# A change to a kernel

A Trainium2 kernel in raw Bass for eight cores. Each change is traced through the code before it is run; then its result is given, and at the end why.

## The inputs

The reference program's inputs, by name, type and shape, before any split over the cores:

~~~text
x: float32 [32, 128, 128]
ctx_1024: float32 [32, 128, 128]
mask_BxSxS2_ik1: int32 [32, 128, 128]
L0_attn_phazor_init_re: float32 [128]
L0_attn_phazor_init_im: float32 [128]
L0_attn_phazor_angle: float32 [128]
L0_attn_ln_minus_ln_phazor_abs: float32 [128]
L0_attn_last_conv_re: float32 [128]
L0_attn_last_conv_im: float32 [128]
L0_attn_ln_phazor_scale: float32 [128]
L0_xattn_Wq: float32 [128, 128]
L0_xattn_bq: float32 [128]
L0_xattn_Wk: float32 [128, 128]
L0_xattn_bk: float32 [128]
L0_xattn_Wv: float32 [128, 128]
L0_xattn_bv: float32 [128]
L0_xattn_Wo: float32 [128, 128]
L0_xattn_bo: float32 [128]
L0_ffn_w_gate: float32 [352, 128]
L0_ffn_w_up: float32 [352, 128]
L0_ffn_w_down: float32 [128, 352]
~~~

## The kernel

This version passes the check below. Parts that the changes do not touch are left out, as marked.

~~~python
from contextlib import ExitStack
import numpy as np
import concourse.bass as bass
from concourse import mybir
F32 = mybir.dt.float32
BF16 = mybir.dt.bfloat16
I32 = mybir.dt.int32
ALU = mybir.AluOpType
ACT = mybir.ActivationFunctionType
AX_X = mybir.AxisListType.X
CORES = 8
P = 128
BATCH = 32
B = BATCH // CORES
S = 128
D = 128
H = 16
DK = D // H
G = 4
NG = H // G
F = 352
NT = -(-F // P)
FT = [(c, min(P, F - c)) for c in range(0, F, P)]
WCOLS = 2 * NT * P + F
BLOCK = 16
NX, NB, NW = D // BLOCK, F // BLOCK, WCOLS // BLOCK
EPS = 1e-5
# ... lines 28 to 33 stand in the diff
TWO_PI = 6.283185307179586
TURN = 6.283185
ROUND = 1.5 * 2.0 ** 23
# ... lines 37 to 39 left out
Q_GATHERS = ((0, 1), (1, 2), (2, B))
# ... lines 41 to 43 left out
STEPS = S + 1
PAR = 7
EARLY = PAR + STEPS + P
LATE = 4 * D + 3 + D + H
def build_decoder(nc, x, early, late, ctx, mask, wf, out):
    with ExitStack() as stack:
        def sb(name, shape, dt=F32):
            return stack.enter_context(nc.sbuf_tensor(name, shape, dt))
        def each(name, shape, dt=F32):
            return [sb(f"{name}{b}", shape, dt) for b in range(B)]
        def sem(name):
            return stack.enter_context(nc.semaphore(name))
        bank = [stack.enter_context(nc.psum_tensor(f"bank{i}", [P, 512], F32)) for i in range(8)]
        X = sb("X", [P, B, D])
        EARLY_SB = sb("EARLY_SB", [P, EARLY])
        LATE_SB = sb("LATE_SB", [P, LATE])
        CTXT = sb("CTXT", [P, B * S])
# ... lines 61 to 64 left out
        IF = EARLY_SB[:, PAR + STEPS:EARLY]
        WT = LATE_SB[:, 0:4 * D].rearrange("p (j d) -> p j d", j=4)
# ... lines 67 to 87 left out
        ST1, ST2, ST3 = (each(f"ST{i}_", [P, 6]) for i in (1, 2, 3))
        MV1, MV2, MV3 = (each(f"MV{i}_", [P, 2]) for i in (1, 2, 3))
        VE1, VE2, VE3 = (each(f"VE{i}_", [P, 1]) for i in (1, 2, 3))
        RS1, RS2, RS3 = (each(f"RS{i}_", [P, 1]) for i in (1, 2, 3))
        XN1 = each("XN1_", [P, D])
        U = each("U", [P, 2, S])
        W = each("W", [P, 2, S])
        M = each("M", [P, 2, S])
        X1 = each("X1_", [P, D])
        X1B = each("X1B", [P, D])
        XN2 = each("XN2_", [P, D])
        XT = each("XT", [P, S])
        QPARTS = sb("QPARTS", [P, 3, B * S], BF16)
        KPARTS = sb("KPARTS", [P, 3, B * S], BF16)
        QS = sb("QS", [P, HL, B * S], BF16)
        KS = sb("KS", [P, HL, B * S], BF16)
        BQK = sb("BQK", [P, 2])
        VZ = sb("VZ", [P, B, H, 32])
        MB = sb("MB", [P, B * S], BF16)
        NM = each("NM", [P, H])
        MS = each("MS", [P, MROWS, H], BF16)
        MT = each("MT", [MROWS * H, S], BF16)
        PT = [[[sb(f"PT{i}_{r}{e}", [P, G * S]) for e in range(2)] for r in range(2)] for i in range(2)]
        OT = each("OT", [P, 2 * S])
        RZ = each("RZ", [P, H])
# ... lines 113 to 119 stand in the diff
        GG = each("GG", [P, F])
        HH = each("HH", [P, F])
        HQ = each("HQ", [P, F])
        HQT = each("HQT", [P, NT, S])
        OUT = each("OUT", [P, D])
        WFQ = sb("WFQ", [P, WCOLS])
        WGU = sb("WGU", [P, 2, F])
        WD = sb("WD", [P, NT, D])
        class Fp4:
            def __init__(self, name, width):
                n = width // BLOCK
                self.n = n
                self.max, self.nudged, self.minus_scale, self.inv = (
                    sb(f"{name}_{part}", [P, n]) for part in ("max", "nudged", "minus_scale", "inv"))
# ... lines 134 to 137 left out
        q_x = [Fp4(f"q_x{b}", D) for b in range(B)]
        q_h = [Fp4(f"q_h{b}", F) for b in range(B)]
# ... lines 140 to 148 left out
        warmed = sem("warmed")
        act_table = sem("act_table")
# ... lines 151 to 157 stand in the diff
        k_done, v_done, q_done = sem("k_done"), sem("v_done"), sem("q_done")
        kp1_ready, kp2_ready, kp3_ready = (sem(f"k{n}_ready") for n in ("p1", "p2", "p3"))
# ... lines 160 to 168 left out
        s_done, max_done, m1_ready, m2_ready = (sem(n) for n in ("s_done", "max_done", "m1_ready", "m2_ready"))
        mT_done, mt_ready = sem("mT_done"), sem("mt_ready")
        st_done, exp_done, pv_done, ot_ready, oT_done = (
            sem(n) for n in ("st_done", "exp_done", "pv_done", "ot_ready", "oT_done"))
        rz_ready, on_ready, onT_done, ont_ready = (sem(n) for n in ("rz_ready", "on_ready", "onT_done", "ont_ready"))
        x2_done, x2_ready = sem("x2_done"), sem("x2_ready")
# ... lines 175 to 187 stand in the diff
        xn1T_ps, x1_ps, xT_ps = bank[5][:, 0:S], bank[6][:, 0:D], bank[7][:, 0:S]
# ... lines 189 to 197 stand in the diff
        def half(e):
            return slice(e * TILE, (e + 1) * TILE)
# ... lines 200 to 205 left out
        def _(sp):
            def load(dst, src, arrived):
                sp.dma_start(dst, src).then_inc(arrived, 16)
            def gather_k(c):
                part = K_PARTS[c]
                sp.wait_ge(ks_clear, 1)
                sp.wait_ge((kp1_ready, kp2_ready, kp3_ready)[part], 1)
                sp.dma_start(KS[c:P:DK, :, :], KPARTS[:, part, :]).then_inc(ks_in, 16)
            def gather_q(n, c):
                part, (first, end) = Q_PARTS[c], Q_GATHERS[n]
                cols = slice(first * S, end * S)
                sp.wait_ge(qs_clear, 1)
# ... lines 218 to 224 stand in the diff
            load(CTXT[:], ctx, ctx_in)
            load(LATE_SB[:], late, late_in)
            load(MI[:], mask, mask_in)
            load(X[:, 2:B, :], x[:, 2:B, :], x_in[2])
# ... lines 229 to 255 left out
            sp.wait_ge(out_stored, 16 * B)
        @block.gpsimd
        def _(pool):
# ... lines 259 to 268 left out
            def carry_decay():
                pool.wait_ge(carry_steps, 2)
                pool.tensor_tensor(carry[:], carry_sum[:], mag[:], ALU.mult).then_inc(carry_ready, 1)
            def bias_o(b):
                pool.wait_ge(x1_ready, b + 1)
                pool.wait_ge(late_in, 16)
                pool.tensor_tensor(X1B[b][:], X1[b][:], BO, ALU.add).then_inc(x1b_ready, 1)
# ... lines 276 to 295 left out
            parts = [(0, NT * P), (NT * P, 2 * NT * P), (2 * NT * P, WCOLS)]
            def weights(j, step):
                c0, c1 = parts[j]
                w, n0, n1 = slice(c0, c1), c0 // BLOCK, c1 // BLOCK
                n = n1 - n0
                if step == 0:
                    pool.wait_ge(w_inv, 1)
                    pool.tensor_tensor(blocks(q_w.norm[:, w]), blocks(WF[:, w]), spread(q_w.inv[:, n0:n1], n),
                                       ALU.mult).then_inc(w_norm, 1)
                elif step == 1:
                    pool.wait_ge(w_magic, j + 1)
                    pool.tensor_tensor(q_w.sum[:, w], q_w.norm[:, w], q_w.magic[:, w], ALU.add).then_inc(w_sum, 1)
                elif step == 2:
                    pool.wait_ge(w_sum, j + 1)
                    pool.tensor_tensor(q_w.grid[:, w], q_w.magic[:, w], q_w.sum[:, w], ALU.subtract)\
                        .then_inc(w_grid, 1)
                else:
                    pool.wait_ge(w_grid, j + 1)
                    pool.wait_ge(w_scale, 1)
# ... lines 315 to 335 stand in the diff
            power1(1)
            clear_v(0)
# ... lines 338 to 379 left out
        def _(act):
# ... lines 381 to 386 left out
            def decay_powers():
                act.wait_ge(decay_steps, 1)
                act.activation(col[:, 2:3], col[:, 1:2], ACT.Exp).then_inc(act_table, 1)
                act.activation(mag[:], steps[:, 1:STEPS], ACT.Exp, scale=col[:, 1:2]).then_inc(act_table, 1)
# ... lines 391 to 396 left out
            def identity():
                act.activation(IB[:], IF, ACT.Identity).then_inc(ib_ready, 1)
            def minus_identity():
                act.activation(minus_IB[:], IF, ACT.Identity, scale=-1.0).then_inc(ni_ready, 1)
            def first_x():
                act.dma_start(X[:, 0:1, :], x[:, 0:1, :]).then_inc(x_in[0], 16)
            def forward_terms():
                act.wait_ge(act_table, 4)
                act.wait_ge(gate_steps, 2)
                act.activation(ab_tmp[:], wave[:, :, 0:S], ACT.Identity, scale=GC[:, 1:2]).then_inc(forward_steps, 1)
# ... lines 407 to 411 left out
            def take_bias():
                act.wait_ge(bias_done, 1)
                act.activation(BQK[:], bias_ps, ACT.Identity).then_inc(bias_ready, 1)
            def keys():
                act.wait_ge(k_done, 1)
                act.wait_ge(bias_ready, 1)
                act.activation(KPARTS[:, 0, :], k_ps, ACT.Identity, bias=bk).then_inc(kp1_ready, 1)
            def values():
# ... lines 420 to 423 left out
                for e in range(2):
                    act.activation(vz[:, :, e, DK * e:DK * (e + 1)], v[:, :, e, :], ACT.Identity).then_inc(v_ready, 1)
            def selector():
                act.wait_ge(late_in, 16)
                act.activation(SEL[:], heads[0:MROWS * H], ACT.Identity).then_inc(sel_ready, 1)
            def keys_second():
                act.wait_ge(k_less, 1)
                act.activation(KPARTS[:, 1, :], k_ps, ACT.Identity, bias=bk).then_inc(kp2_ready, 1)
            def keys_third():
                act.wait_ge(k_less, 2)
                act.activation(KPARTS[:, 2, :], k_ps, ACT.Identity, bias=bk).then_inc(kp3_ready, 1)
            def take_x1(b):
                act.wait_ge(stat2, b + 1)
                act.activation(X1[b][:], x1_ps, ACT.Identity).then_inc(x1_ready, 1)
            def take_xT(b):
                act.wait_ge(xT_done, b + 1)
                act.activation(XT[b][:], xT_ps, ACT.Identity).then_inc(xt_ready, 1)
            def take_q(b):
                act.wait_ge(q_done, b + 1)
                act.activation(QPARTS[:, 0, row(b)], q_ps, ACT.Identity, bias=bq).then_inc(qp1_ready, 1)
            def second_q(b):
                act.wait_ge(q_less, 2 * b + 1)
                act.activation(QPARTS[:, 1, row(b)], q_ps, ACT.Identity, bias=bq).then_inc(qp2_ready, 1)
            def third_q(b):
                act.wait_ge(q_less, 2 * b + 2)
# ... lines 449 to 458 stand in the diff
                act.activation(MT[b][:], mT_ps, ACT.Identity).then_inc(mt_ready, 1)
            def exps(b, r, e):
# ... lines 461 to 463 left out
                act.activation(PT[b % 2][r][e][:], bank[2 + e][:], ACT.Exp, scale=SCALE).then_inc(exp_done, 1)
            def take_o(b):
                act.wait_ge(pv_done, b + 1)
                act.activation(OT[b][:], pv_ps, ACT.Identity).then_inc(ot_ready, 1)
            def take_on(b):
# ... lines 469 to 487 stand in the diff
                act.wait_ge(w_norm, j + 1)
# ... lines 489 to 501 stand in the diff
            decay_powers()
            identity()
# ... lines 504 to 543 left out
            weights_abs(2)
            exps(1, 0, 0)
            exps(1, 0, 1)
            take_on(0)
            take_x2(0)
            exps(1, 1, 0)
            exps(1, 1, 1)
            take_mT(2)
            take_o(1)
# ... lines 553 to 558 stand in the diff
            absolute_x(0)
            take_weights()
            take_mT(3)
            take_o(2)
# ... lines 563 to 568 stand in the diff
            exps(3, 1, 1)
            take_x2(2)
            gate(0)
# ... lines 572 to 577 stand in the diff
            take_x2(3)
            take_xq(2)
# ... lines 580 to 582 left out
            take_out(0)
# ... lines 584 to 588 left out
            take_out(1)
            take_h(2)
# ... lines 591 to 597 stand in the diff
                dve.wait_ge(early_in, 16)
                dve.scalar_tensor_tensor(col[:, 3:4], par[:, 4:5], 1.0 / TWO_PI, par[:, 6:7], ALU.mult, ALU.mult)\
                    .then_inc(turn_steps, 1)
            def whole_turns():
                dve.wait_ge(turn_steps, 1)
                dve.tensor_scalar(col[:, 4:5], col[:, 3:4], ROUND, ROUND, ALU.add, ALU.subtract).then_inc(turn_steps, 1)
            def part_turns():
                dve.wait_ge(turn_steps, 2)
                dve.tensor_tensor(col[:, 5:6], col[:, 3:4], col[:, 4:5], ALU.subtract).then_inc(turn_steps, 1)
            def angles():
                dve.wait_ge(turn_steps, 3)
                dve.tensor_scalar(ang[:, 0, :], steps, col[:, 5:6], 0.25, ALU.mult, ALU.add).then_inc(turn_steps, 1)
                dve.tensor_scalar(ang[:, 1, :], steps, col[:, 5:6], None, ALU.mult).then_inc(turn_steps, 1)
            def whole_angles():
                dve.wait_ge(turn_steps, 5)
                dve.tensor_scalar(rnd[:], ang[:], ROUND, ROUND, ALU.add, ALU.subtract).then_inc(turn_steps, 1)
            def part_angles():
                dve.wait_ge(turn_steps, 6)
                dve.tensor_tensor(ang[:], ang[:], rnd[:], ALU.subtract).then_inc(turn_steps, 1)
# ... lines 617 to 620 left out
            def decays():
                dve.wait_ge(act_table, 2)
                dve.tensor_scalar(DECAY[:], steps[:, 0:S].unsqueeze(1).broadcast_to([P, 2, S]), 1.0, col[:, 2:3],
                                  ALU.min, ALU.mult).then_inc(decay_steps, 1)
            def phazor_gate():
                dve.wait_ge(act_table, 2)
                dve.tensor_scalar(col[:, 6:7], col[:, 2:3], -1.0, 1.0, ALU.mult, ALU.add).then_inc(gate_steps, 1)
            def gate_factors():
                dve.wait_ge(gate_steps, 1)
                dve.tensor_scalar(GC[:], par[:, 0:4], col[:, 6:7], None, ALU.mult).then_inc(gate_steps, 1)
            cos, sin = wave[:, 0, :], wave[:, 1, :]
            def forward_cos():
                dve.wait_ge(forward_steps, 1)
                dve.scalar_tensor_tensor(AB[:, 0, :], cos[:, 0:S], GC[:, 0:1], ab_tmp[:, 1, :],
                                         ALU.mult, ALU.subtract).then_inc(ab_ready, 1)
            def forward_sin():
                dve.wait_ge(forward_steps, 1)
                dve.scalar_tensor_tensor(AB[:, 1, :], sin[:, 0:S], GC[:, 0:1], ab_tmp[:, 0, :],
                                         ALU.mult, ALU.add).then_inc(ab_ready, 1)
            def carry_cos():
                dve.wait_ge(carry_steps, 1)
                dve.scalar_tensor_tensor(carry_sum[:], cos[:, 1:STEPS], GC[:, 2:3], carry_tmp[:],
                                         ALU.mult, ALU.subtract).then_inc(carry_steps, 1)
# ... lines 644 to 646 left out
            def add_eps(b, mv, ve, mv_done, ve_done):
                dve.wait_ge(mv_done, b + 1)
                dve.tensor_scalar(ve[b][:], mv[b][:, 1:2], EPS, None, ALU.add).then_inc(ve_done, 1)
            def stats1(b):
                dve.wait_ge(x_in[min(b, 2)], 16)
                dve.bn_stats(ST1[b][:], X[:, b, :]).then_inc(stat1, 1)
# ... lines 653 to 656 left out
            def stats2(b):
                dve.wait_ge(x1_done, b + 1)
                dve.bn_stats(ST2[b][:], x1_ps).then_inc(stat2, 1)
            def aggregate2(b):
                aggregate(b, ST2, MV2, stat2, mv2)
# ... lines 662 to 669 stand in the diff
                add_eps(b, MV3, VE3, mv3, ve3)
            def norm1(b):
                dve.wait_ge(rs1, b + 1)
                dve.tensor_scalar(XN1[b][:], X[:, b, :], MV1[b][:, 0:1], RS1[b][:], ALU.subtract, ALU.mult)\
                    .then_inc(xn1_ready, 1)
            def turn_back(b):
                dve.wait_ge(xn1T_done, b + 1)
                dve.wait_ge(act_table, 4)
                dve.tensor_tensor(U[b][:], xn1T_ps.unsqueeze(1).broadcast_to([P, 2, S]), wave[:, :, 0:S],
                                  ALU.mult).then_inc(u_ready, 1)
            def scan(b):
                dve.wait_ge(u_ready, b + 1)
                dve.wait_ge(decay_steps, 2)
                dve.tensor_tensor_scan(W[b][:].rearrange("p c s -> p (c s)"), DECAY[:].rearrange("p c s -> p (c s)"),
                                       U[b][:].rearrange("p c s -> p (c s)"), 0.0, ALU.mult, ALU.add)\
                    .then_inc(w_ready, 1)
            def turn_forward(b):
                dve.wait_ge(w_ready, b + 1)
                dve.wait_ge(ab_ready, 2)
                dve.tensor_tensor(M[b][:], W[b][:], AB[:], ALU.mult).then_inc(m_ready, 1)
# ... lines 690 to 699 left out
            def weights_inverse():
                dve.wait_ge(w_nudged, 1)
                dve.reciprocal(q_w.inv[:], q_w.nudged[:]).then_inc(w_inv, 1)
# ... lines 703 to 708 left out
            def maxima(b, r, e):
                dve.wait_ge(s_done, 2 * b + r + 1)
                dve.tensor_reduce(NM[b][:, 2 * G * r + e:2 * G * (r + 1):2],
                                  bank[e][:].rearrange("p (j k) -> p j k", j=G),
                                  AX_X, ALU.max).then_inc(max_done, 1)
            def max_first(b):
                dve.wait_ge(max_done, NG * (b + 1))
                dve.tensor_scalar(MS[b][:, 0, :], NM[b][:], -1.0, None, ALU.mult).then_inc(m1_ready, 1)
            def max_second(b):
                dve.wait_ge(m1_ready, b + 1)
                dve.scalar_tensor_tensor(MS[b][:, 1, :], NM[b][:], -1.0, MS[b][:, 0, :], ALU.mult, ALU.subtract)\
# ... lines 720 to 726 left out
            def normalise(b):
                dve.wait_ge(rz_ready, b + 1)
                dve.tensor_tensor(ON[b][:].rearrange("p (t e d) -> p t e d", e=2, d=DK),
                                  o[:, :, 0:16].rearrange("p t (e d) -> p t e d", e=2),
                                  RZ[b][:].rearrange("p (t e) -> p t e", e=2).unsqueeze(3)
                                  .broadcast_to([P, H // 2, 2, DK]), ALU.mult).then_inc(on_ready, 1)
            def norm2(b):
                dve.wait_ge(rs2, b + 1)
# ... lines 735 to 784 stand in the diff
            exponent()
            part_turns()
# ... lines 787 to 863 left out
            stats3(0)
            aggregate3(0)
            max_first(2)
            max_second(2)
# ... lines 868 to 874 stand in the diff
            maxima(3, 1, 0)
            maxima(3, 1, 1)
            quantise_x(0, 1)
            quantise_x(0, 2)
# ... lines 879 to 891 stand in the diff
            quantise_x(1, 1)
            quantise_x(1, 2)
# ... lines 894 to 899 stand in the diff
            eps3(2)
            gated(0)
            hidden(0)
# ... lines 903 to 909 stand in the diff
            quantise_x(2, 2)
            normalise(3)
            quantise_x(2, 3)
            gated(1)
            quantise_x(2, 4)
# ... lines 915 to 928 stand in the diff
            gated(2)
            quantise_x(3, 2)
            hidden(2)
            quantise_x(3, 3)
            quantise_h(2, 0)
# ... lines 934 to 945 stand in the diff
            quantise_h(3, 1)
            quantise_h(3, 2)
# ... lines 948 to 954 stand in the diff
                if when == 'queries turned':
                    pe.wait_ge(xt_ready, b)
                if when == 'weights taken':
                    pe.wait_ge(xt_ready, B)
                    pe.wait_ge(wd_ready, NT)
                if when == 'scores done':
                    pe.wait_ge(exp_done, NG * B)
                spare = bank[7] if when in ('queries turned', 'weights taken') else bank[2]
# ... lines 963 to 965 left out
            def turn_x(b):
# ... lines 967 to 970 left out
                pe.transpose(xn1T_ps, XN1[b][:], IF).then_inc(xn1T_done, 1)
# ... lines 972 to 983 left out
            def turn_x2(b):
# ... lines 985 to 987 left out
                pe.transpose(xT_ps, XN2[b][:], IF).then_inc(xT_done, 1)
            def by_half(dst, w, src):
                for e in range(2):
                    mm = pe.matmul(dst[half(e), :], w[:, e:P:2], src, start=True, stop=True)
                return mm
            def order_bias():
                pe.wait_ge(late_in, 16)
                by_half(bias_ps, IF, LATE_SB[:, 4 * D:4 * D + 2]).then_inc(bias_done, 1)
# ... lines 996 to 1001 left out
            def less_q(b, part):
                pe.wait_ge((qp1_ready, qp2_ready)[part], b + 1)
                pe.matmul(q_ps, minus_IB[:], QPARTS[:, part, row(b)], start=False, stop=True,
                          skip_group_check=True).then_inc(q_less, 1)
            def less_k(part):
                pe.wait_ge((kp1_ready, kp2_ready)[part], 1)
                pe.wait_ge(ni_ready, 1)
                pe.matmul(k_ps, minus_IB[:], KPARTS[:, part, :], start=False, stop=True,
                          skip_group_check=True).then_inc(k_less, 1)
# ... lines 1011 to 1014 left out
            def project_v():
                for b in range(B):
                    mm = pe.matmul(v_ps[:, row(b)], CTXT[:, row(b)], WT[:, 2, :], start=True, stop=True)
                mm.then_inc(v_done, 1)
            def scores(b, r):
# ... lines 1020 to 1037 left out
                for j in range(G):
                    for e in range(2):
                        mm = pe.matmul(bank[e][:, j * S:(j + 1) * S], QS[half(e), G * r + j, row(b)],
# ... lines 1041 to 1050 left out
            def scores_T(b, r):
                n = 2 * b + r
                for e in range(2):
                    if n >= 1:
                        pe.wait_ge(exp_done, 2 * n - 1 + e)
# ... lines 1056 to 1062 left out
            def less_max(b, r):
# ... lines 1064 to 1066 left out
                for e in range(2):
                    for j in range(G):
                        h = 2 * (G * r + j) + e
                        mm = pe.matmul(bank[2 + e][:, j * S:(j + 1) * S],
                                       SEL[:, h:h + 1].broadcast_to([MROWS * H, S]), MT[b][:],
                                       start=False, stop=(j == G - 1), skip_group_check=True)
                mm.then_inc(st_done, 1)
            def weigh_v(b, r):
                pe.wait_ge(exp_done, NG * b + 2 * r + 2)
                if r == 0 and b == 0:
                    pe.wait_ge(qp3_ready, B)
                elif r == 0:
                    pe.wait_ge(x2_ready, b)
                for e in range(2):
                    for t in range(4):
                        h = 8 * r + 2 * t + e
                        mm = pe.matmul(pv_ps[32 * t:32 * (t + 1), r * S:(r + 1) * S], VZ[:, b, h, :],
                                       PT[b % 2][r][e][:, t * S:(t + 1) * S], start=(e == 0), stop=(e == 1),
                                       skip_group_check=True, tile_position=(0, 32 * t))
                if r == 1:
                    mm.then_inc(pv_done, 1)
            def turn_o(b):
                pe.wait_ge(ot_ready, b + 1)
                for r in range(2):
                    mm = pe.transpose(oT_ps[:, r * S:(r + 1) * S], OT[b][:, r * S:(r + 1) * S], IF)
                mm.then_inc(oT_done, 1)
            def turn_on(b):
                pe.wait_ge(on_ready, b + 1)
                pe.transpose(onT_ps, ON[b][:], IF).then_inc(onT_done, 1)
            def project_o(b):
                pe.wait_ge(x1b_ready, b + 1)
                pe.wait_ge(ont_ready, b + 1)
                pe.matmul(x2_ps, IF, X1B[b][:], start=True, stop=False, skip_group_check=True)
                pe.matmul(x2_ps, ONT[b][:], WT[:, 3, :], start=False, stop=True, skip_group_check=True)\
                    .then_inc(x2_done, 1)
            def turn_weights():
                pe.wait_ge(u_ready, B)
# ... lines 1104 to 1147 stand in the diff
            keep_warm(4, 'start')
            turn_x(1)
# ... lines 1150 to 1252 left out
            down(0)
# ... lines 1254 to 1260 left out
            down(1)
            keep_warm(2, 'scores done')
            turn_h(2)
            keep_warm(3, 'scores done')
            down(2)
# ... lines 1266 to 1272 stand in the diff
           L0_ffn_w_gate, L0_ffn_w_up, L0_ffn_w_down):
    import concourse.bacc as bacc
# ... lines 1275 to 1277 left out
    for j, v in enumerate((L0_attn_phazor_init_re, L0_attn_phazor_init_im, L0_attn_last_conv_re,
# ... lines 1279 to 1284 left out
    by_dim = np.arange(D).reshape(H, DK).T.reshape(-1)
    for j, w in enumerate((arr(L0_xattn_Wq)[by_dim], arr(L0_xattn_Wk)[by_dim], L0_xattn_Wv, L0_xattn_Wo)):
        late[:, j * D:(j + 1) * D] = arr(w).T
    late[:, 4 * D] = arr(L0_xattn_bq)[by_dim]
    late[:, 4 * D + 1] = arr(L0_xattn_bk)[by_dim]
    late[:, 4 * D + 2] = arr(L0_xattn_bv)
# ... lines 1291 to 1293 left out
    for side, w in enumerate((L0_ffn_w_gate, L0_ffn_w_up)):
        for j, (c, rows) in enumerate(FT):
            at = (side * NT + j) * P
# ... lines 1297 to 1302 left out
    for c in range(CORES):
        rows = slice(c * B, (c + 1) * B)
# ... lines 1305 to 1316 left out
~~~

## The check

Each version is built for the chip and then run in the instruction-level simulator with its race detector on. The run must end, and the outputs must be finite and agree with the reference within bounds. A version can fail by a data race, a semaphore race, a deadlock, NaN or inf, wrong values, a read of memory that it has not written, or a refusal by the build. The simulator fills memory that was never written with NaN and refuses most reads of bytes that still belong to an earlier tile.

## Change 1, to the kernel above

~~~diff
--- before.py
+++ after.py
@@ -28,6 +28,7 @@
 SCALE = DK ** -0.5
 MASKED = -float(2 ** 60)
 TINY_SCALE = 1e-12
+TURNED = (0, 1, 2)
 TIE_DOWN = 1.0 + 2.0 ** -22
 MAGIC_UNIT = 2.0 ** 22
 LEAST_MAGIC = MAGIC_UNIT * (1.0 + 2.0 ** -7)
@@ -113,7 +114,7 @@
         ON = each("ON", [P, D])
         ONT = each("ONT", [P, S])
         X2 = each("X2_", [P, D])
-        XN3 = each("XN3_", [P, D])
+        XC = each("XC", [P, D])
         XQ = each("XQ", [P, D])
         XQT = each("XQT", [P, S])
         SG = each("SG", [P, F])
@@ -151,7 +152,8 @@
         ab_ready, carry_ready = sem("ab_ready"), sem("carry_ready")
         stat1, mv1, ve1, rs1, xn1_ready = (sem(n) for n in ("stat1", "mv1", "ve1", "rs1", "xn1_ready"))
         stat2, mv2, ve2, rs2, xn2_ready = (sem(n) for n in ("stat2", "mv2", "ve2", "rs2", "xn2_ready"))
-        stat3, mv3, ve3, rs3, xn3_ready = (sem(n) for n in ("stat3", "mv3", "ve3", "rs3", "xn3_ready"))
+        stat3, mv3, ve3, rs3 = (sem(n) for n in ("stat3", "mv3", "ve3", "rs3"))
+        xc_ready = [sem(f"xc_ready{b}") for b in range(B)]
         xn1T_done, u_ready, w_ready, m_ready = (sem(n) for n in ("xn1T_done", "u_ready", "w_ready", "m_ready"))
         x1_done, x1_ready, x1b_ready = sem("x1_done"), sem("x1_ready"), sem("x1b_ready")
         xT_done, xt_ready = sem("xT_done"), sem("xt_ready")
@@ -175,13 +177,16 @@
         w_max, w_nudged, w_scale, w_inv, w_norm, w_abs, w_magic, w_sum, w_grid, wfq_ready = (
             sem(f"w_{n}") for n in ("max", "nudged", "scale", "inv", "norm", "abs", "magic", "sum", "grid", "q_ready"))
         wT_done, wgu_ready, wd_ready = sem("wT_done"), sem("wgu_ready"), sem("wd_ready")
+        x_scaled, h_scaled = ([sem(f"{n}_scaled{b}") for b in range(B)] for n in "xh")
         x_stage = [sem(f"x_stage{b}") for b in range(B)]
         h_stage = [sem(f"h_stage{b}") for b in range(B)]
         xq_ready, hq_ready = ([sem(f"{n}q_ready{b}") for b in range(B)] for n in "xh")
         xqT_done, xqt_ready = sem("xqT_done"), sem("xqt_ready")
+        gate_done = sem("gate_done")
         gu_done, sg_ready, gg_ready, hh_ready = sem("gu_done"), sem("sg_ready"), sem("gg_ready"), sem("hh_ready")
         hT_done, hqt_ready = sem("hT_done"), sem("hqt_ready")
         down_done, out_ready = sem("down_done"), sem("out_ready")
+        last_hqt_ready, last_out_ready = sem("last_hqt_ready"), sem("last_out_ready")
         out_stored = sem("out_stored")
         k_ps, v_ps = bank[0][:], bank[1][:]
         q_ps, bias_ps = bank[4][:, 0:S], bank[4][:, S:S + 2]
@@ -189,9 +194,11 @@
         mT_ps = bank[6][0:MROWS * H, 384:384 + S // 2].bitcast(BF16)
         pv_ps, oT_ps = bank[4][:, 0:2 * S], bank[4][:, 2 * S:4 * S]
         onT_ps, x2_ps = bank[4][:, 0:S], bank[4][:, S:2 * S]
-        gate_ps, xqT_ps = bank[5][:, 0:F], bank[5][:, F:F + S]
-        up_ps = bank[6][:, 0:F]
-        hT_ps, down_ps = bank[7][:, 0:NT * S], bank[7][:, NT * S:NT * S + D]
+        gate_ps, xqT_ps = ([bank[i][:, c] for i in (5, 5, 5, 3)] for c in (slice(0, F), slice(F, F + S)))
+        up_ps = [bank[i][:, 0:F] for i in (6, 6, 6, 1)]
+        hT_ps = [[bank[i][:, c:c + S] for i, c in at] for at in
+                 [((7, 0), (7, S), (7, 2 * S))] * (B - 1) + [((0, 0), (0, S), (1, 0))]]
+        down_ps = [bank[7][:, NT * S:NT * S + D]] * (B - 1) + [bank[6][:, 0:D]]
         def row(b):
             return slice(b * S, (b + 1) * S)
         bq, bk = BQK[:, 0:1], BQK[:, 1:2]
@@ -218,7 +225,10 @@
                 sp.wait_ge((qp1_ready, qp2_ready, qp3_ready)[part], end)
                 sp.dma_start(QS[c:P:DK, :, cols], QPARTS[:, part, cols]).then_inc(qs_in[n], 16)
             def store(b):
-                sp.wait_ge(out_ready, b + 1)
+                if b < B - 1:
+                    sp.wait_ge(out_ready, b + 1)
+                else:
+                    sp.wait_ge(last_out_ready, 1)
                 sp.dma_start(out[b], OUT[b][:]).then_inc(out_stored, 16)
             load(EARLY_SB[:], early, early_in)
             load(X[:, 1:2, :], x[:, 1:2, :], x_in[1])
@@ -315,21 +325,22 @@
                     pool.tensor_tensor(blocks(WFQ[:, w]), blocks(q_w.grid[:, w]), spread(q_w.minus_scale[:, n0:n1], n),
                                        ALU.mult).then_inc(wfq_ready, 1)
             def divide(q, stage, src):
-                pool.wait_ge(stage, 4)
+                pool.wait_ge(stage, 3)
                 pool.tensor_tensor(blocks(q.norm[:]), blocks(src[:]), spread(q.inv[:], q.n), ALU.mult)\
                     .then_inc(stage, 1)
-            def rescale(q, stage, dst, dst_ready):
-                pool.wait_ge(stage, 8)
+            def rescale(q, stage, scaled, dst, dst_ready):
+                pool.wait_ge(stage, 7)
+                pool.wait_ge(scaled, 1)
                 pool.tensor_tensor(blocks(dst[:]), blocks(q.grid[:]), spread(q.minus_scale[:], q.n), ALU.mult)\
                     .then_inc(dst_ready, 1)
             def divide_x(b):
-                divide(q_x[b], x_stage[b], XN3[b])
+                divide(q_x[b], x_stage[b], XC[b])
             def rescale_x(b):
-                rescale(q_x[b], x_stage[b], XQ[b], xq_ready[b])
+                rescale(q_x[b], x_stage[b], x_scaled[b], XQ[b], xq_ready[b])
             def divide_h(b):
                 divide(q_h[b], h_stage[b], HH[b])
             def rescale_h(b):
-                rescale(q_h[b], h_stage[b], HQ[b], hq_ready[b])
+                rescale(q_h[b], h_stage[b], h_scaled[b], HQ[b], hq_ready[b])
             pool.wait_ge(pool_const, 2)
             clear_q()
             power1(0)
@@ -449,10 +460,10 @@
                 act.activation(QPARTS[:, 2, row(b)], q_ps, ACT.Identity, bias=bq).then_inc(qp3_ready, 1)
             def take_weights():
                 act.wait_ge(wT_done, 1)
-                act.activation(WGU[:, 0, :], gate_ps, ACT.Identity).then_inc(wgu_ready, 1)
-                act.activation(WGU[:, 1, :], up_ps, ACT.Identity).then_inc(wgu_ready, 1)
+                act.activation(WGU[:, 0, :], gate_ps[0], ACT.Identity).then_inc(wgu_ready, 1)
+                act.activation(WGU[:, 1, :], up_ps[0], ACT.Identity).then_inc(wgu_ready, 1)
                 for j, (c, rows) in enumerate(FT):
-                    act.activation(WD[0:rows, j, :], hT_ps[0:rows, j * D:(j + 1) * D], ACT.Identity)\
+                    act.activation(WD[0:rows, j, :], hT_ps[0][j][0:rows, :], ACT.Identity)\
                         .then_inc(wd_ready, 1)
             def take_mT(b):
                 act.wait_ge(mT_done, b + 1)
@@ -469,19 +480,24 @@
                 act.wait_ge(onT_done, b + 1)
                 act.activation(ONT[b][:], onT_ps, ACT.Identity, bias=bv).then_inc(ont_ready, 1)
             def take_x2(b):
-                act.wait_ge(x2_done, b + 1)
+                act.wait_ge(stat3, b + 1)
                 act.activation(X2[b][:], x2_ps, ACT.Identity).then_inc(x2_ready, 1)
+            def turned(b):
+                act.wait_ge(mv3, b + 1)
+                act.wait_ge(x2_ready, b + 1)
+                act.activation(XC[b][:], X2[b][:], ACT.Identity, bias=MV3[b][:, 0:1], scale=-1.0)\
+                    .then_inc(xc_ready[b], 1)
             def take_xq(b):
                 act.wait_ge(xqT_done, b + 1)
-                act.activation(XQT[b][:], xqT_ps, ACT.Identity).then_inc(xqt_ready, 1)
+                act.activation(XQT[b][:], xqT_ps[b], ACT.Identity).then_inc(xqt_ready, 1)
             def gate(b):
-                act.wait_ge(gu_done, b + 1)
-                act.activation(SG[b][:], gate_ps, ACT.Tanh, scale=0.5).then_inc(sg_ready, 1)
+                act.wait_ge(gate_done, b + 1)
+                act.activation(SG[b][:], gate_ps[b], ACT.Tanh, scale=0.5).then_inc(sg_ready, 1)
             def absolute_x(b):
-                act.wait_ge(x_stage[b], 5)
+                act.wait_ge(x_stage[b], 4)
                 act.activation(q_x[b].magic[:], q_x[b].norm[:], ACT.Abs, scale=MAGIC_UNIT).then_inc(x_stage[b], 1)
             def absolute_h(b):
-                act.wait_ge(h_stage[b], 5)
+                act.wait_ge(h_stage[b], 4)
                 act.activation(q_h[b].magic[:], q_h[b].norm[:], ACT.Abs, scale=MAGIC_UNIT).then_inc(h_stage[b], 1)
             def weights_abs(j):
                 w = slice(j * NT * P, min((j + 1) * NT * P, WCOLS))
@@ -489,13 +505,15 @@
                 act.activation(q_w.magic[:, w], q_w.norm[:, w], ACT.Abs, scale=MAGIC_UNIT).then_inc(w_abs, 1)
             def take_h(b):
                 act.wait_ge(hT_done, b + 1)
-                act.activation(HQT[b][:, 0:NT - 1, :], hT_ps[:, 0:(NT - 1) * S], ACT.Identity).then_inc(hqt_ready, 1)
+                i = 7 if b < B - 1 else 0
+                act.activation(HQT[b][:, 0:NT - 1, :], bank[i][:, 0:(NT - 1) * S], ACT.Identity).then_inc(hqt_ready, 1)
                 rows = FT[-1][1]
-                act.activation(HQT[b][0:rows, NT - 1, :], hT_ps[0:rows, (NT - 1) * S:NT * S], ACT.Identity)\
-                    .then_inc(hqt_ready, 1)
+                if b < B - 1:
+                    act.activation(HQT[b][0:rows, NT - 1, :], hT_ps[b][NT - 1][0:rows, :], ACT.Identity)\
+                        .then_inc(hqt_ready, 1)
             def take_out(b):
                 act.wait_ge(down_done, b + 1)
-                act.activation(OUT[b][:], down_ps, ACT.Identity).then_inc(out_ready, 1)
+                act.activation(OUT[b][:], down_ps[b], ACT.Identity).then_inc(out_ready, 1)
             first_x()
             preload()
             decay()
@@ -553,6 +571,7 @@
             exps(2, 0, 0)
             exps(2, 0, 1)
             take_on(1)
+            turned(0)
             exps(2, 1, 0)
             take_x2(1)
             exps(2, 1, 1)
@@ -563,6 +582,7 @@
             exps(3, 0, 0)
             exps(3, 0, 1)
             take_on(2)
+            turned(1)
             absolute_x(1)
             take_xq(0)
             exps(3, 1, 0)
@@ -572,6 +592,7 @@
             take_o(3)
             take_xq(1)
             gate(1)
+            turned(2)
             absolute_x(2)
             take_on(3)
             absolute_h(0)
@@ -591,7 +612,6 @@
             absolute_h(3)
             take_out(2)
             take_h(3)
-            take_out(3)
         @block.vector
         def _(dve):
             def turns():
@@ -662,8 +682,8 @@
             def eps2(b):
                 add_eps(b, MV2, VE2, mv2, ve2)
             def stats3(b):
-                dve.wait_ge(x2_ready, b + 1)
-                dve.bn_stats(ST3[b][:], X2[b][:]).then_inc(stat3, 1)
+                dve.wait_ge(x2_done, b + 1)
+                dve.bn_stats(ST3[b][:], x2_ps).then_inc(stat3, 1)
             def aggregate3(b):
                 aggregate(b, ST3, MV3, stat3, mv3)
             def eps3(b):
@@ -735,50 +755,69 @@
                 dve.wait_ge(x1_ready, b + 1)
                 dve.tensor_scalar(XN2[b][:], X1[b][:], MV2[b][:, 0:1], RS2[b][:], ALU.subtract, ALU.mult)\
                     .then_inc(xn2_ready, 1)
-            def norm3(b):
-                dve.wait_ge(rs3, b + 1)
-                dve.tensor_scalar(XN3[b][:], X2[b][:], MV3[b][:, 0:1], RS3[b][:], ALU.subtract, ALU.mult)\
-                    .then_inc(xn3_ready, 1)
-            def quantise(step, q, stage, src, src_ready, b, dst, dst_ready, times=1.0):
+            def centred(b):
+                dve.wait_ge(mv3, b + 1)
+                dve.wait_ge(x2_ready, b + 1)
+                dve.tensor_scalar(XC[b][:], X2[b][:], MV3[b][:, 0:1], None, ALU.subtract).then_inc(xc_ready[b], 1)
+            def quantise(step, q, stage, src, src_ready, scaled, dst, dst_ready, least):
                 if step == 0:
-                    dve.wait_ge(src_ready, b + 1)
+                    dve.wait_ge(*src_ready)
                     dve.tensor_reduce(q.max[:], blocks(src[:]), AX_X, ALU.max, apply_absolute_value=True)\
                         .then_inc(stage, 1)
                 elif step == 1:
                     dve.wait_ge(stage, 1)
-                    dve.tensor_scalar(q.nudged[:], q.max[:], TIE_DOWN / 6.0, times * TINY_SCALE, ALU.mult, ALU.max)\
+                    dve.tensor_scalar(q.nudged[:], q.max[:], TIE_DOWN / 6.0, least, ALU.mult, ALU.max)\
                         .then_inc(stage, 1)
-                    dve.tensor_scalar(q.minus_scale[:], q.max[:], -1.0 / (6.0 * times), -TINY_SCALE,
-                                      ALU.mult, ALU.min).then_inc(stage, 1)
                 elif step == 2:
-                    dve.wait_ge(stage, 3)
+                    dve.wait_ge(stage, 2)
                     dve.reciprocal(q.inv[:], q.nudged[:]).then_inc(stage, 1)
                 elif step == 3:
-                    dve.wait_ge(stage, 4)
+                    dve.wait_ge(stage, 3)
                     dve.tensor_tensor(blocks(q.norm[:]), blocks(src[:]), spread(q.inv[:], q.n), ALU.mult)\
                         .then_inc(stage, 1)
                 elif step == 4:
-                    dve.wait_ge(stage, 6)
+                    dve.wait_ge(stage, 5)
                     dve.scalar_tensor_tensor(q.sum[:], q.magic[:], LEAST_MAGIC, q.norm[:], ALU.max, ALU.add)\
                         .then_inc(stage, 1)
                 elif step == 5:
-                    dve.wait_ge(stage, 7)
+                    dve.wait_ge(stage, 6)
                     dve.scalar_tensor_tensor(q.grid[:], q.magic[:], LEAST_MAGIC, q.sum[:], ALU.max, ALU.subtract)\
                         .then_inc(stage, 1)
                 else:
-                    dve.wait_ge(stage, 8)
+                    dve.wait_ge(stage, 7)
+                    dve.wait_ge(scaled, 1)
                     dve.tensor_tensor(blocks(dst[:]), blocks(q.grid[:]), spread(q.minus_scale[:], q.n), ALU.mult)\
                         .then_inc(dst_ready, 1)
             def quantise_x(b, step):
-                quantise(step, q_x[b], x_stage[b], XN3[b], xn3_ready, b, XQ[b], xq_ready[b])
+                quantise(step, q_x[b], x_stage[b], XC[b], (xc_ready[b], 1), x_scaled[b], XQ[b], xq_ready[b],
+                         TINY_SCALE * EPS ** 0.5)
+            def scale_x(b):
+                dve.wait_ge(x_stage[b], 1)
+                dve.wait_ge(rs3, b + 1)
+                dve.tensor_scalar(q_x[b].minus_scale[:], q_x[b].max[:], RS3[b][:],
+                                  1.0 / 6.0 if b in TURNED else -1.0 / 6.0, ALU.mult, ALU.mult).then_inc(x_scaled[b], 1)
             def gated(b):
                 dve.wait_ge(sg_ready, b + 1)
-                dve.scalar_tensor_tensor(GG[b][:], SG[b][:], 1.0, gate_ps, ALU.add, ALU.mult).then_inc(gg_ready, 1)
+                dve.scalar_tensor_tensor(GG[b][:], SG[b][:], 1.0, gate_ps[b], ALU.add, ALU.mult).then_inc(gg_ready, 1)
             def hidden(b):
                 dve.wait_ge(gg_ready, b + 1)
-                dve.tensor_tensor(HH[b][:], GG[b][:], up_ps, ALU.mult).then_inc(hh_ready, 1)
+                dve.wait_ge(gu_done, b + 1)
+                dve.tensor_tensor(HH[b][:], GG[b][:], up_ps[b], ALU.mult).then_inc(hh_ready, 1)
             def quantise_h(b, step):
-                quantise(step, q_h[b], h_stage[b], HH[b], hh_ready, b, HQ[b], hq_ready[b], 2.0)
+                quantise(step, q_h[b], h_stage[b], HH[b], (hh_ready, b + 1), h_scaled[b], HQ[b], hq_ready[b],
+                         2.0 * TINY_SCALE)
+            def scale_h(b):
+                dve.wait_ge(h_stage[b], 1)
+                dve.tensor_scalar(q_h[b].minus_scale[:], q_h[b].max[:], -1.0 / 12.0, -TINY_SCALE, ALU.mult, ALU.min)\
+                    .then_inc(h_scaled[b], 1)
+            def take_last_h():
+                dve.wait_ge(hT_done, B)
+                rows = FT[-1][1]
+                dve.tensor_copy(HQT[B - 1][0:rows, NT - 1, :], hT_ps[B - 1][NT - 1][0:rows, :])\
+                    .then_inc(last_hqt_ready, 1)
+            def last_out():
+                dve.wait_ge(down_done, B)
+                dve.tensor_tensor(OUT[B - 1][:], down_ps[B - 1], X2[B - 1][:], ALU.add).then_inc(last_out_ready, 1)
             clear_k()
             turns()
             whole_turns()
@@ -868,7 +907,6 @@
             eps3(0)
             maxima(3, 0, 0)
             maxima(3, 0, 1)
-            norm3(0)
             invert_sums(1)
             normalise(1)
             quantise_x(0, 0)
@@ -879,13 +917,13 @@
             quantise_x(0, 3)
             max_first(3)
             max_second(3)
+            stats3(1)
             quantise_x(0, 4)
-            stats3(1)
             quantise_x(0, 5)
+            scale_x(0)
             quantise_x(0, 6)
             aggregate3(1)
             eps3(1)
-            norm3(1)
             invert_sums(2)
             normalise(2)
             quantise_x(1, 0)
@@ -894,6 +932,7 @@
             quantise_x(1, 3)
             quantise_x(1, 4)
             quantise_x(1, 5)
+            scale_x(1)
             quantise_x(1, 6)
             stats3(2)
             aggregate3(2)
@@ -903,7 +942,6 @@
             quantise_h(0, 0)
             invert_sums(3)
             quantise_h(0, 1)
-            norm3(2)
             quantise_h(0, 2)
             quantise_x(2, 0)
             quantise_x(2, 1)
@@ -915,14 +953,16 @@
             hidden(1)
             quantise_x(2, 5)
             quantise_h(0, 4)
+            scale_x(2)
             quantise_x(2, 6)
+            scale_h(0)
             quantise_h(0, 5)
             stats3(3)
             aggregate3(3)
             eps3(3)
             quantise_h(1, 0)
             quantise_h(1, 1)
-            norm3(3)
+            centred(3)
             quantise_h(1, 2)
             quantise_x(3, 0)
             quantise_x(3, 1)
@@ -934,12 +974,15 @@
             quantise_x(3, 4)
             quantise_x(3, 5)
             quantise_h(2, 1)
+            scale_x(3)
             quantise_x(3, 6)
             quantise_h(1, 4)
             quantise_h(2, 2)
+            scale_h(1)
             quantise_h(1, 5)
             gated(3)
             quantise_h(2, 4)
+            scale_h(2)
             quantise_h(2, 5)
             hidden(3)
             quantise_h(3, 0)
@@ -948,7 +991,10 @@
             quantise_h(3, 3)
             quantise_h(3, 4)
             quantise_h(3, 5)
+            scale_h(3)
             quantise_h(3, 6)
+            take_last_h()
+            last_out()
         @block.tensor
         def _(pe):
             def keep_warm(n, when, b=0):
@@ -1104,44 +1150,62 @@
                 pe.wait_ge(x1_ready, B)
                 pe.wait_ge(xt_ready, B)
                 pe.wait_ge(wfq_ready, 3)
-                for side, dst in enumerate((gate_ps, up_ps)):
+                for side, dst in enumerate((gate_ps[0], up_ps[0])):
                     for j, (c, rows) in enumerate(FT):
                         at = (side * NT + j) * P
                         pe.transpose(dst[:, c:c + rows], WFQ[0:rows, at:at + P], IF[0:rows, 0:rows])
                 for j, (c, rows) in enumerate(FT):
                     at = 2 * NT * P + c
-                    mm = pe.transpose(hT_ps[0:rows, j * D:(j + 1) * D], WFQ[:, at:at + rows], IF)
+                    mm = pe.transpose(hT_ps[0][j][0:rows, :], WFQ[:, at:at + rows], IF)
                 mm.then_inc(wT_done, 1)
             def turn_xq(b):
                 pe.wait_ge(xq_ready[b], 1)
                 if b == 0:
                     pe.wait_ge(wgu_ready, 1)
+                elif b < B - 1:
+                    pe.wait_ge(gg_ready, b)
                 else:
-                    pe.wait_ge(gg_ready, b)
-                pe.transpose(xqT_ps, XQ[b][:], IF).then_inc(xqT_done, 1)
+                    pe.wait_ge(exp_done, NG * B)
+                pe.transpose(xqT_ps[b], XQ[b][:], IF).then_inc(xqT_done, 1)
             def gate_up(b):
                 pe.wait_ge(xqt_ready, b + 1)
                 pe.wait_ge(wgu_ready, 2)
-                if b >= 1:
+                if b == B - 1:
+                    pe.wait_ge(max_done, NG * B)
+                elif b >= 1:
                     pe.wait_ge(hh_ready, b)
-                pe.matmul(gate_ps, XQT[b][:], WGU[:, 0, :], start=True, stop=True)
-                pe.matmul(up_ps, XQT[b][:], WGU[:, 1, :], start=True, stop=True).then_inc(gu_done, 1)
+                pe.matmul(gate_ps[b], XQT[b][:], WGU[:, 0, :], start=True, stop=True).then_inc(gate_done, 1)
+                pe.matmul(up_ps[b], XQT[b][:], WGU[:, 1, :], start=True, stop=True).then_inc(gu_done, 1)
             def turn_h(b):
                 pe.wait_ge(hq_ready[b], 1)
                 if b == 0:
                     pe.wait_ge(wd_ready, NT)
+                elif b < B - 1:
+                    pe.wait_ge(out_ready, b)
                 else:
-                    pe.wait_ge(out_ready, b)
+                    pe.wait_ge(max_done, NG * B)
                 for j, (c, rows) in enumerate(FT):
-                    mm = pe.transpose(hT_ps[0:rows, j * S:(j + 1) * S], HQ[b][:, c:c + rows], IF)
+                    mm = pe.transpose(hT_ps[b][j][0:rows, :], HQ[b][:, c:c + rows], IF)
                 mm.then_inc(hT_done, 1)
             def down(b):
                 pe.wait_ge(hqt_ready, 2 * (b + 1))
                 pe.wait_ge(x2_ready, b + 1)
-                pe.matmul(down_ps, IF, X2[b][:], start=True, stop=False, skip_group_check=True)
+                pe.matmul(down_ps[b], IF, X2[b][:], start=True, stop=False, skip_group_check=True)
                 for j, (c, rows) in enumerate(FT):
-                    mm = pe.matmul(down_ps, HQT[b][0:rows, j, :], WD[0:rows, j, :], start=False, stop=(j == NT - 1),
-                                   skip_group_check=True)
+                    mm = pe.matmul(down_ps[b], HQT[b][0:rows, j, :], WD[0:rows, j, :], start=False,
+                                   stop=(j == NT - 1), skip_group_check=True)
+                mm.then_inc(down_done, 1)
+            def last_down():
+                b = B - 1
+                pe.wait_ge(hh_ready, b)
+                for j in (2, 0, 1):
+                    rows = FT[j][1]
+                    if j == 2:
+                        pe.wait_ge(last_hqt_ready, 1)
+                    else:
+                        pe.wait_ge(hqt_ready, 2 * b + 1)
+                    mm = pe.matmul(down_ps[b], HQT[b][0:rows, j, :], WD[0:rows, j, :], start=(j == 2),
+                                   stop=(j == 1), skip_group_check=True)
                 mm.then_inc(down_done, 1)
             keep_warm(13, 'start')
             turn_x(0)
@@ -1266,7 +1330,7 @@
             keep_warm(5, 'scores done')
             turn_h(3)
             keep_warm(3, 'scores done')
-            down(3)
+            last_down()
 def kernel(x, ctx_1024, mask_BxSxS2_ik1, L0_attn_phazor_init_re, L0_attn_phazor_init_im, L0_attn_phazor_angle,
            L0_attn_ln_minus_ln_phazor_abs, L0_attn_last_conv_re, L0_attn_last_conv_im, L0_attn_ln_phazor_scale,
            L0_xattn_Wq, L0_xattn_bq, L0_xattn_Wk, L0_xattn_bk, L0_xattn_Wv, L0_xattn_bv, L0_xattn_Wo, L0_xattn_bo,
~~~

### Trace

**Step 1. Hunks in order.**
- `TURNED` is new. `XN3` becomes `XC` with the same shape.
- `xn3_ready` is replaced by `xc_ready[b]`. New semaphores are `x_scaled[b]`, `h_scaled[b]`, `gate_done`, `last_hqt_ready` and `last_out_ready`.
- PSUM views become lists. For b=3, gate and xqT are in bank 3, up in bank 1, hT in banks 0, 0 and 1, and down in bank 6.
- SP `store(3)` waits on `last_out_ready`.
- Pool `divide` and `rescale` use stages 3 and 7, plus `scaled`.
- ACT: `take_x2` waits `stat3`, `turned` is new, `gate` waits `gate_done`, `take_h(3)` takes two blocks, and `take_out(3)` is gone.
- DVE: `stats3` reads PSUM. `centred`, `scale_x`, `scale_h`, `take_last_h` and `last_out` are new. Calls are reordered and `norm3` is gone.
- PE: new waits in `turn_xq`, `gate_up` and `turn_h`, and `last_down` is new.

**Step 2. Stage counts.** Step 0 gives 1, step 1 now gives only 2, `reciprocal` gives 3, the divide gives 4, ACT Abs gives 5, the sum 6 and the grid 7. The waits read 1, 2, 3, 4, 5, 6, 7 in the same order, and Pool's are 3 and 7. Each increment is behind the previous value, so no wait can be met by another increment. `minus_scale` is written once per b, by `scale_x` or `scale_h`, and every rescaler waits `scaled` at 1. `xc_ready` is per b, so the ACT and DVE producers never share a counter.

**Step 3. Signs and values.** Does the turned form cancel? `turned` computes -x + mean, so norm is negative and `grid = magic - sum` holds plus the quantised centred x. `scale_x` uses +1/6 for b in 0, 1, 2, giving the right sign. For b=3, `centred` gives x - mean, grid is negated and -1/6 restores it. RS3 multiplies in at the scale, and the ratio to the block maximum does not change. The floor `TINY_SCALE * EPS ** 0.5` keeps `inv` finite. A zero block has grid 0 and scale 0, hence 0. For h, `2.0 * TINY_SCALE` and -1/12 equal the old `times=2.0`. Rounding differs slightly, which could move a rare tie.

**Step 4. Bank 4 under `stats3`.** The TensorE write ends at `x2_done`, DVE reads, then ACT reads after `stat3, b + 1`. Could ACT and DVE collide there? `take_x2` is behind the DVE increment. The next TensorE writer of bank 4 is `weigh_v(b+1, 0)`, with `pe.wait_ge(x2_ready, b)` in its own index, that is after both reads. The Trainium skill's PSUM page forbids even two concurrent reads in one bank, and this chain keeps them apart.

**Step 5. Does the new ACT-on-DVE wait close a cycle?**
- `take_x2(1)` stands before `exps(2,1,1)` and `absolute_x(0)`. DVE issues `stats3(1)` before `quantise_x(0, 4)`, which needs `absolute_x(0)`. The old order would have hung. The moved line avoids it.
- Ahead of `stats3(1)`, `quantise_x(0,0)` needs `turned(0)`, which is ahead of `take_x2(1)` on ACT and needs only `mv3` 1 and `x2_ready` 1.
- Also ahead are `maxima(3,1,*)`, which need scores(3,1) on the PE. If that call stood behind `weigh_v(2,0)` (x2_ready 2) a cycle would close. The PE call list there is left out, as is what precedes `stats3(0)` on DVE. No printed line shows that order.

**Step 6. Later batches.**
- `turned(1)` needs `aggregate3(1)`, behind `quantise_x(0,6)`, whose Abs is earlier on ACT. `take_on(2)` before it needs `normalise(2)`, which needs `take_o(2)`, also earlier.
- `take_x2(2)` needs `stats3(2)`, behind `quantise_x(1,6)`. `absolute_x(1)` and `turned(1)` are earlier on ACT.
- `turned(2)` follows `gate(1)`, which needs `hidden(0)` and `gated(0)`. Both precede `quantise_x(2,0)`, the consumer.
- `take_x2(3)` needs `stats3(3)`, behind `quantise_h(0,4)`, `quantise_x(2,4)` and `gated(1)`. `absolute_h(0)`, `absolute_x(2)` and `gate(1)` are all earlier on ACT. `centred(3)` then waits x2_ready 4 with nothing circular.
- `scale_x(b)` follows `eps3(b)` for b = 0, 1, 2 and 3; the producer of `rs3` is left out.

**Step 7. Gate and up.** `gate_done` lets ACT read the gate bank while TensorE writes up. For b<3 these are banks 5 and 6, and for b=3 banks 3 and 1. `hidden` adds `gu_done, b + 1` before reading up. `gated` waits `sg_ready`, so it never reads beside ACT's Tanh.

For b=3: `turn_xq(3)` writes bank 3 columns 352 to 479 after `exp_done` 16, so every exps read is over. `gate_up(3)` rewrites bank 3 after `xqt_ready` 4. Bank 1 is free after `max_done` 16.

**Step 8. `turn_h(3)`.** It writes bank 0 columns 0:256 and bank 1 columns 0:128 on 96 rows. Bank 1 holds up[3]. Is `hidden(3)` finished? `hq_ready[3]` comes from `quantise_h(3, 6)`, which depends on stage 7 and so on `hh_ready` 4. ACT `take_h(3)` reads bank 0, while DVE `take_last_h` reads bank 1, both after `hT_done` 4. The banks differ, so there is no collision. Destinations `HQT[3][:, 0:2]` and `[0:96, 2]` are disjoint.

**Step 9. `last_down`.** `hqt_ready` reaches 2+2+2+1 = 7, equal to `2 * b + 1`. `last_hqt_ready` reaches 1. The bank 6 reader `hidden(2)` is covered by `hh_ready` 3, and earlier mT and x1 reads precede the up writes. j=2 starts with `start=True`, clearing the bank's bits and overwriting; 0 and 1 accumulate on the same columns; the increment is on the last matmul. Keep-warm in 'scores done' uses bank 2 after `exp_done` 16, which touches none of these.

**Step 10. Output.** `last_out` has one PSUM input and `X2[3]` from SBUF, legal on VectorE. DVE already waited `x2_ready` 4 in `centred(3)`, so X2 is visible. It adds the residual that `down` adds through the identity. `store(3)` waits `last_out_ready` 1. `turn_h(1)` and `turn_h(2)` need `out_ready` 1 and 2, both from remaining `take_out` calls, and `store(2)` needs 3 from `take_out(2)`. No printed waiter asks for a fourth.

**Step 11. Operands and space.** `bn_stats` from PSUM is already used in `stats2`. A pointer scalar beside an immediate in `scale_x` is a plain tensor_scalar. ACT bias from `MV3` is a [P,1] fp32, written before `mv3`. SBUF does not grow. About 14 semaphores are added; the total is not formable from the printed lines.

**Step 12. Weighing.** No printed line closes a fault. The riskiest new access is the DVE read of bank 4 with ACT now behind it. The race side is closed by `act.wait_ge(stat3, b + 1)`, and the printed hang path by `stats3(1)` placed ahead of `quantise_x(0, 4)`. The residual risk is a cycle through the unprinted PE order. The forecast is a pass.

Verdict before the run: it passes the check (chance of passing: 80 in 100).

### Result

The version passed the check.

## Why change 1 passed

A near version deadlocked:

~~~text
DeadlockException: Deadlock detected!
simulate(): machine quiescent with 47 timeline(s) still parked — deadlock:
  core 0 I-126: parked on SemWait { wait: SyncWait { sync_type: semaphore, id: 237, ant_name: Some("out_ready"), wait_mode: sem_ge_imm, wait_value: Some(1), wait_reg: None }, receive_overhead_ns: 0 }
  core 0 I-1304: parked on SemWait { wait: SyncWait { sync_type: semaphore, id: 189, ant_name: Some("x2_ready"), wait_mode: sem_ge_imm, wait_value: Some(2), wait_reg: None }, receive_overhead_ns: 29 }
[cut]
~~~

From that version to this one:

~~~diff
--- before.py
+++ after.py
@@ -565,5 +565,4 @@
             take_on(0)
             take_x2(0)
-            turned(0)
             exps(1, 1, 0)
             exps(1, 1, 1)
@@ -573,7 +572,7 @@
             exps(2, 0, 1)
             take_on(1)
+            turned(0)
             exps(2, 1, 0)
             take_x2(1)
-            turned(1)
             exps(2, 1, 1)
             absolute_x(0)
@@ -584,4 +583,5 @@
             exps(3, 0, 1)
             take_on(2)
+            turned(1)
             absolute_x(1)
             take_xq(0)
@@ -589,9 +589,9 @@
             exps(3, 1, 1)
             take_x2(2)
-            turned(2)
             gate(0)
             take_o(3)
             take_xq(1)
             gate(1)
+            turned(2)
             absolute_x(2)
             take_on(3)
@@ -918,6 +918,6 @@
             max_first(3)
             max_second(3)
+            stats3(1)
             quantise_x(0, 4)
-            stats3(1)
             quantise_x(0, 5)
             scale_x(0)
~~~

The easiest place to break is the new wait of ACT on DVE. `take_x2(b)` now waits `act.wait_ge(stat3, b + 1)`, and on ACT `take_x2(1)` stands before `absolute_x(0)`. On DVE, `quantise_x(0, 4)` waits for stage 5, which `absolute_x(0)` supplies. So `stats3(1)` has to be issued ahead of `quantise_x(0, 4)`, and here it is. `turned(1)` is under the same rule. It waits `mv3` 2, but `aggregate3(1)` follows `quantise_x(0, 6)`, so `turned(1)` must come after `absolute_x(0)`. It does, after `take_on(2)`.

The near version broke both. `stats3(1)` followed `quantise_x(0, 4)`, so `take_x2(1)` never raised `x2_ready` to 2. The message shows I-1304 parked on `x2_ready` at 2, likely the wait of `weigh_v(2, 0)`. I-126, parked on `out_ready` at 1, is likely `store(0)`, a downstream victim. Even with `stats3(1)` moved, `turned(1)` directly behind `take_x2(1)` would close a second cycle (not run alone).

The rule comes from the code: each engine stops at its own waits in program order. The bank 4 reads stay apart because ACT waits for `stat3`, which DVE raises when its read completes.

On a chip. No chip run of this version is shown, and a pass in the simulator leaves that open.

The trace in hindsight. The forecast was right. Step 5 decided it: it put `take_x2(1)` before `absolute_x(0)` and found that the old place of `stats3(1)` would hang, which agrees with the near run. Step 6 gave the matching reason for `turned(1)`: `aggregate3(1)` is behind `quantise_x(0,6)`, "whose Abs is earlier on ACT". Recounted: `hqt_ready` reaches 7, and the net gain is 14 semaphores. Step 5 left the PE order of `scores(3, 1)` and the lines ahead of `stats3(0)` open, and step 6 the producer of `rs3`; the pass settles these for the simulator. The doubt in step 3 over rounding ties did not exceed the bounds.

To carry over. When a PSUM evacuation on one engine is made to wait for a statistic from another, list both engines' orders and check that the statistic is issued before anything that needs later work of the waiting engine. Check each new consumer of the aggregated statistic in the same way.
